# Two attention layers, gated FFN and tanh FFN over sixteen tiles

A Trainium2 kernel in raw Bass, and a series of changes to it. Each change is traced through the code, then its result is given.

The kernel streams sixteen tiles of 512 tokens through a linear-attention layer, a five-matrix gated FFN, a softmax-attention layer with folded weights, and a tanh FFN. Every compute engine walks the same step list: PROLOGUE, FIRST, a `Fori` of 14 trips over PLAN, then LAST and TAIL, so that one trip works on three neighbouring tiles at once. PSUM is two rings of four banks, `ffn_fill` and `att_fill`; the tensor engine raises a bank's `full` semaphore, and the engine that drains the bank raises its `taken` semaphore. `Counts` turns the position in the list into the semaphore value to wait for, adding a per-trip rate inside the loop. The gated FFN's activations are split into float32r high and low parts, and the CHECK steps choose a plain fp32 path if the weights have low bits set.

## The inputs

The reference program's inputs, by name, type and shape:

~~~text
L0_attn_x: float32 [16, 512, 256]
L0_attn_Wq: float32 [256, 256]
L0_attn_bq: float32 [256]
L0_attn_Wk: float32 [256, 256]
L0_attn_Wv: float32 [256, 256]
L0_attn_bv: float32 [256]
L0_attn_Wo: float32 [256, 256]
L0_attn_bo: float32 [256]
L0_ffn_w1_w: float32 [1024, 256]
L0_ffn_w1_s: float32 [1024]
L0_ffn_w2_w: float32 [1024, 256]
L0_ffn_w2_s: float32 [1024]
L0_ffn_h1_w: float32 [1024, 1024]
L0_ffn_h1_s: float32 [1024]
L0_ffn_h2_w: float32 [1024, 1024]
L0_ffn_h2_s: float32 [1024]
L0_ffn_w3_w: float32 [256, 1024]
L0_ffn_w3_s: float32 [256]
L1_attn_w_q: float32 [256, 256]
L1_attn_b_q: float32 [256]
L1_attn_w_k: float32 [256, 256]
L1_attn_b_k: float32 [256]
L1_attn_w_v: float32 [256, 256]
L1_attn_b_v: float32 [256]
L1_attn_w_out: float32 [256, 256]
L1_attn_b_out: float32 [256]
L1_ffn_weight: float32 [256, 256]
L1_ffn_aux_weight1: float32 [256, 256]
L1_ffn_aux_weight2: float32 [256, 256]
L1_ffn_bias: float32 [256]
~~~

## The kernel

This version passes the check below.

~~~python
from contextlib import ExitStack
import numpy as np
import concourse.bass as bass
from concourse import mybir
F32 = mybir.dt.float32
F32R = mybir.dt.float32r
U32 = mybir.dt.uint32
I32 = mybir.dt.int32
ALU = mybir.AluOpType
ACT = mybir.ActivationFunctionType
AX = mybir.AxisListType
P = 128
D = 256
KD = D // P
HID = 1024
KH = HID // P
S = 512
NB = S // P
T = 16
HEAD = 16
HT = S // 2
HB = HT // P
PAIRS = KH // 2
SLOTS = 4
RING = 4
EPS = 1e-5
LOWBITS = 0xFFF
CHUNK = 512
LN = {"ln_stats": 3, "ln_pow": 1, "xn_ready": 1}
ADDS = {
    "U": {"ffn_fill": 2, "hi_ready": 1, "ffn_ready": 1},
    "G": {"ffn_fill": 1, "hi_ready": 1, "ffn_ready": 1},
    "H": {"ffn_fill": 1, "hi_ready": 1, "ffn_ready": 1},
    "W": {"ffn_fill": 1, "b_done": 1},
    "BL": LN,
    "BT": {"ffn_fill": 1, "bt_hi": 1},
    "AL": {**LN, "bias_added": 1, "a_tile": 1},
    "CL": {**LN, "bias_added": 1, "key_bias": 2},
    "CL2": LN,
    "T": {"att_fill": 2},
    "AKV": {"att_fill": 1, "k_silu": 1, "phik_ready": 1},
    "AQ": {"att_fill": 2, "phiq_ready": 2},
    "AS": {"att_fill": 1},
    "AM": {"att_fill": 1},
    "AO": {"att_fill": 2},
    "CV": {"att_fill": 2},
    "CZ": {"att_fill": 2},
    "CS": {"att_fill": 1, "row_max": 2, "exp_bias": 1},
    "CP": {"att_fill": 1},
    "CO": {"att_fill": 1, "inverse": 1},
    "CF": {"att_fill": 4, "tanh_done": 4, "out_ready": 1},
    "PREP": {},
    "FOLD": {"att_fill": 6},
    "CHECK": {"att_fill": 1, "check_low": 0, "check_sum": 0, "check_red": 1},
}
NOT_SEMAPHORES = {"ffn_fill", "att_fill", "a_tile"}
def steps_from(plan):
    steps = []
    for word in plan.split():
        who, _, name = word.rpartition(":")
        kind = "CL2" if name == "CL2" else name.rstrip("0123456789")
        digits = name[len(kind):]
        steps.append((kind, int(digits) if digits else 0, who))
    return steps
PLAN = steps_from("""
    c:CL U0 U1 U2 U3 G0 c:T G1 c:CV c:CZ G2 c:CS0 c:CS1 c:CP0 c:CS2 c:CP1 c:CS3 G3 c:CO0 c:CP2 H0 c:CO1 c:CP3
    H1 c:CO2 c:CO3 c:CL2 H2 BL1 H3 c:T BT1 a:AL W0 c:CF
    U0 a:T U1 a:AKV0 a:AKV1 U2 a:AKV2 a:AKV3 U3 a:AQ G0 G1 a:AS G2 a:AM G3 a:AO H0 n:BL0 H1 H2 H3 n:BT0 W1""")
def only(*whose):
    return [s for s in PLAN if s[2] in whose]
def with_checks(steps, behind):
    out, behind = [], dict(behind)
    for s in steps:
        out.append(s)
        if s[:2] in behind:
            out.append(("CHECK", behind.pop(s[:2]), ""))
    return out
CHECKED = ["w12", "h1", "h2", "w3"]
def total(steps):
    out = {}
    for s in steps:
        for name, n in adds(s).items():
            out[name] = out.get(name, 0) + n
    return out
def adds(step):
    more = dict(ADDS[step[0]])
    if step[0] == "CHECK":
        more["check_low"] = more["check_sum"] = CHECK_CHUNKS[step[1]]
    return more
CHECK_CHUNKS = [2 * KD * HID // CHUNK, KH * HID // CHUNK, KH * HID // CHUNK, KH * D // CHUNK]
class Counts:
    def __init__(self, start, rate=None, it=None):
        self.now, self.rate, self.it = dict(start), rate or {}, it
        self.seen = {}
    def value(self, name, k=0):
        v = self.now.get(name, 0) + k
        r = self.rate.get(name, 0)
        return v if self.it is None or not r else self.it * r + v
    def bank(self, ring, k):
        v = self.now.get(ring, 0) + k
        n, r = v // RING + 1, self.rate.get(ring, 0) // RING
        return v % RING, (n if self.it is None or not r else self.it * r + n)
    def ago(self, ring, kind, j):
        return self.seen[kind, j][ring] - self.now[ring]
    def ahead(self, step):
        self.seen[step[:2]] = dict(self.now)
        for name, n in adds(step).items():
            self.now[name] = self.now.get(name, 0) + n
def before(value):
    return None if isinstance(value, int) and value <= 1 else value - 1
PROLOGUE = steps_from("a:AL PREP a:T a:AKV0 a:AKV1 a:AKV2 a:AKV3 a:AQ a:AS a:AM a:AO n:BL0 n:BT0 FOLD CHECK0 CHECK1")
FIRST = with_checks(only("", "a", "n"), {("G", 1): 2, ("H", 1): 3})
BODY = PLAN
LAST = only("", "c")
TAIL = only("c")
def build(nc, a):
    with ExitStack() as ctx:
        def sb(name, shape, dt=F32):
            return ctx.enter_context(nc.sbuf_tensor(name, shape, dt))
        def sem(name):
            return ctx.enter_context(nc.semaphore(name))
        banks = {r: [ctx.enter_context(nc.psum_tensor(f"{r}_{b}", [P, 512], F32)) for b in range(RING)]
                 for r in ("ffn_fill", "att_fill")}
        w12 = sb("w12", [P, 2, KD, HID], F32R)
        h1 = sb("h1", [P, KH, HID], F32R)
        h2 = sb("h2", [P, KH, HID], F32R)
        w3 = sb("w3", [P, KH, D], F32R)
        checked = [w12[:].rearrange("p a k n -> p (a k n)"), h1[:].rearrange("p k n -> p (k n)"),
                   h2[:].rearrange("p k n -> p (k n)"), w3[:].rearrange("p k n -> p (k n)")]
        wq = sb("wq", [P, KD, D])
        wkv = sb("wkv", [P, KD, 2 * D])
        wo = sb("wo", [P, KD, D])
        wz = sb("wz", [P, KD, D])
        wvo = sb("wvo", [P, KD, D])
        wf = sb("wf", [P, KD, D])
        scales = sb("scales", [P, 4, KH])
        cols = sb("cols", [P, 4, KD])
        half_bq = sb("half_bq", [P, KD])
        z_bias = sb("z_bias", [P, KD + 1])
        rows = sb("rows", [P, 7, D])
        bv_row, bo_row, s3_row, bout_row, fb_row, vb_row, u_row = (rows[:, r, :] for r in range(7))
        ident = sb("ident", [P, P])
        ones = sb("ones", [P, P])
        head_mask = sb("head_mask", [P, P])
        x = sb("x", [P, SLOTS, NB, D])
        xn_b = sb("xn_b", [P, HB, D])
        xt_hi = sb("xt_hi", [P, KD, HT], F32R)
        xt_lo = sb("xt_lo", [P, KD, HT], F32R)
        act_hi = [sb(f"act{n}_hi", [P, KH, HT], F32R) for n in range(2)]
        act_lo = [sb(f"act{n}_lo", [P, KH, HT], F32R) for n in range(2)]
        gated = sb("gated", [P, 2, 2, HT])
        whole = sb("whole", [P, 3, 2, HT])
        w_tmp = xn_b
        xn_a = sb("xn_a", [P, NB, D])
        xn_c = sb("xn_c", [P, NB, D])
        xt = sb("xt", [P, KD, S])
        qz = sb("qz", [P, KD, S])
        kv_a = sb("kv_a", [P, NB, D])
        kv_b = sb("kv_b", [P, NB, D])
        prob = kv_b[:].rearrange("p (r a) d -> p r (a d)", r=2)
        prob_t = sb("prob_t", [P, 2, NB, P])
        kv = sb("kv", [P, KD, P])
        m_sb = sb("m_sb", [P, KD, D])
        st = sb("st", [P, NB, 6])
        xn_of = {"a": xn_a, "c": xn_c}
        mv = sb("mv", [P, NB, 2])
        var_eps = sb("var_eps", [P, NB])
        minus_half = sb("minus_half", [P, NB])
        rstd = sb("rstd", [P, NB])
        cq = sb("cq", [P, 2, NB])
        sm = sb("sm", [P, 5, NB])
        lowsum = sb("lowsum", [P, 16 + 2])
        flag = sb("flag", [P, 4])
        raw = [x[:, 1 + n // 2, 2 * (n % 2):2 * (n % 2) + 2, :] for n in range(6)]
        raw_q, raw_k, raw_v, raw_out, raw_f, raw_a1 = raw
        spare = whole[:].rearrange("p a b n -> p (a b n)")
        raw_a2 = spare[:, 0:512].rearrange("p (k n) -> p k n", k=KD)
        t1 = spare[:, 512:1024].rearrange("p (k n) -> p k n", k=KD)
        bk_wide = spare[:, 1024:1280].rearrange("p (k n) -> p k n", k=KD)
        bv_wide = spare[:, 1280:1536].rearrange("p (k n) -> p k n", k=KD)
        low = prob_t[:].rearrange("p r a b -> p r (a b)").bitcast(U32)
        squares = kv_b[:].rearrange("p a d -> p (a d)")
        full = {r: [sem(f"{r}_full{b}") for b in range(RING)] for r in banks}
        taken = {r: [sem(f"{r}_taken{b}") for b in range(RING)] for r in banks}
        names = sorted({n for added in ADDS.values() for n in added} - NOT_SEMAPHORES)
        s = {n: sem(n) for n in names}
        x_loaded, x_stored = sem("x_loaded"), sem("x_stored")
        a_loaded, c_loaded, small_loaded = sem("a_loaded"), sem("c_loaded"), sem("small_loaded")
        w_bounced = [sem(f"{n}_bounced") for n in CHECKED]
        w_loaded = [sem(f"{n}_loaded") for n in CHECKED]
        consts, wide = sem("consts"), sem("wide")
        start = {}
        phases = []
        for steps in (PROLOGUE, FIRST):
            phases.append(dict(start))
            for n, k in total(steps).items():
                start[n] = start.get(n, 0) + k
        phases.append(dict(start))
        rate = total(BODY)
        for n, k in rate.items():
            start[n] = start.get(n, 0) + k * (T - 2)
        phases.append(dict(start))
        for n, k in total(LAST).items():
            start[n] = start.get(n, 0) + k
        phases.append(dict(start))
        def walk(eng, part):
            def steps_of(steps, counts, slots):
                for step in steps:
                    part(step, counts, slots)
                    counts.ahead(step)
            steps_of(PROLOGUE, Counts(phases[0]), {"a": 0, "n": 0})
            steps_of(FIRST, Counts(phases[1]), {"": 0, "a": 1, "n": 1})
            with eng.Fori(0, T - 2) as it:
                steps_of(BODY, Counts(phases[2], rate, it),
                         {"c": eng.snap(it % SLOTS), "": eng.snap((it + 1) % SLOTS),
                          "a": eng.snap((it + 2) % SLOTS), "n": eng.snap((it + 2) % SLOTS)})
            steps_of(LAST, Counts(phases[3]), {"c": (T - 2) % SLOTS, "": (T - 1) % SLOTS})
            steps_of(TAIL, Counts(phases[4]), {"c": (T - 1) % SLOTS})
        def wait(eng, which, value):
            if value is not None and not (isinstance(value, int) and value <= 0):
                eng.wait_ge(which, value)
        def wait_apart(eng, which, value):
            if isinstance(value, int):
                eng.wait_ge(which, value)
            else:
                register = eng.to_reg(value)
                eng.wait_ge(consts, 7)
                eng.wait_ge(which, register)
        def to_fill(eng, c, ring, k):
            b, n = c.bank(ring, k)
            wait(eng, taken[ring][b], before(n))
            return banks[ring][b], full[ring][b]
        def filled(eng, c, ring, k):
            b, n = c.bank(ring, k)
            eng.wait_ge(full[ring][b], n)
            return banks[ring][b], taken[ring][b]
        def wait_taken(eng, c, ring, k):
            b, n = c.bank(ring, k)
            eng.wait_ge(taken[ring][b], n)
        two = lambda bank: bank[:].rearrange("p (a n) -> p a n", a=2)
        four = lambda bank: bank[:].rearrange("p (a n) -> p a n", a=4)
        row2 = lambda row: row[:, None, :].broadcast_to([P, 2, D])
        block = ctx.enter_context(nc.Block())
        x_in = a["L0_attn_x"].rearrange("t (b p) d -> t p b d", p=P)
        x_out = a["out"].rearrange("t (b p) d -> t p b d", p=P)
        def km(name):
            return a[name].rearrange("(k p) n -> p k n", p=P)
        @block.sync
        def _(sp):
            sp.dma_start(x[:, 0], x_in[0]).then_inc(x_loaded, 16)
            sp.dma_start(wkv[:, :, 0:D], km("wk0T")).then_inc(a_loaded, 16)
            sp.dma_start(wkv[:, :, D:2 * D], km("wv0T")).then_inc(a_loaded, 16)
            sp.dma_start(wq[:], km("wq0T")).then_inc(a_loaded, 16)
            sp.dma_start(wo[:], km("wo0T")).then_inc(a_loaded, 16)
            for n, name in enumerate(("bq0", "b_q", "b_k", "b_v")):
                sp.dma_start(cols[:, n, :], a[name]).then_inc(small_loaded, 16)
            for n, name in enumerate(("s1", "s2", "s_h1", "s_h2")):
                sp.dma_start(scales[:, n, :], a[name]).then_inc(small_loaded, 16)
            for n, name in enumerate(("L0_attn_bv", "L0_attn_bo", "L0_ffn_w3_s", "L1_attn_b_out", "L1_ffn_bias")):
                sp.dma_start(rows[:, n, :], a[name].rearrange("(o n) -> o n", o=1).broadcast_to([P, D]))\
                  .then_inc(small_loaded, 16)
            parts = [[("w1T", w12[:, 0]), ("w2T", w12[:, 1])], [("h1T", h1[:])], [("h2T", h2[:])], [("w3T", w3[:])]]
            def bounce(layer):
                for name, _ in parts[layer]:
                    sp.dma_start(a["scratch_" + name], a[name]).then_inc(w_bounced[layer], 16)
            def land(layer):
                sp.wait_ge(w_bounced[layer], 16 * len(parts[layer]))
                for name, tile in parts[layer]:
                    sp.dma_start(tile.bitcast(F32), a["scratch_" + name].rearrange("(k p) n -> p k n", p=P))\
                      .then_inc(w_loaded[layer], 16)
            bounce(0)
            for tile, name in ((raw_q, "L1_attn_w_q"), (raw_k, "L1_attn_w_k"), (raw_v, "L1_attn_w_v"),
                               (raw_out, "woutT"), (raw_f, "wfT"), (raw_a1, "L1_ffn_aux_weight1"),
                               (raw_a2, "L1_ffn_aux_weight2")):
                sp.dma_start(tile, km(name)).then_inc(c_loaded, 16)
            bounce(1)
            land(0)
            bounce(2)
            land(1)
            bounce(3)
            land(2)
            land(3)
            c = Counts(phases[0])
            for step in PROLOGUE:
                if step[0] == "FOLD":
                    wait_taken(sp, c, "att_fill", 5)
                c.ahead(step)
            for t in range(1, SLOTS):
                sp.dma_start(x[:, t], x_in[t]).then_inc(x_loaded, 16)
                sp.wait_ge(x_loaded, 16 * (t + 1))
            with sp.Fori(0, T - SLOTS) as t:
                slot = sp.snap(t % SLOTS)
                sp.wait_ge(s["out_ready"], t + 1)
                sp.dma_start(x_out[t], x[:, slot]).then_inc(x_stored, 16)
                wait_apart(sp, x_stored, 16 * t + 16)
                wait_apart(sp, x_loaded, 16 * t + 16 * SLOTS)
                sp.dma_start(x[:, slot], x_in[t + SLOTS]).then_inc(x_loaded, 16)
            for t in range(T - SLOTS, T):
                sp.wait_ge(s["out_ready"], t + 1)
                sp.dma_start(x_out[t], x[:, t % SLOTS]).then_inc(x_stored, 16)
            sp.wait_ge(x_stored, 16 * T)
        @block.gpsimd
        def _(pool):
            pool.memset(ident[:], 0.0).then_inc(consts, 1)
            pool.memset(head_mask[:], 1.0).then_inc(consts, 1)
            pool.memset(ones[:], 1.0).then_inc(consts, 1)
            pool.memset(minus_half[:], -0.5).then_inc(consts, 1)
            pool.wait_ge(consts, 4)
            pool.affine_select(out=ident[:], in_=ident[:], compare_op=ALU.not_equal, fill=1.0, base=0,
                               pattern=[[-1, P]], channel_multiplier=1).then_inc(consts, 1)
            hm = head_mask[:].rearrange("p (g r) -> p g r", r=HEAD)
            pool.affine_select(out=hm, in_=hm, compare_op=ALU.is_ge, fill=0.0, base=0,
                               pattern=[[-HEAD, P // HEAD], [0, HEAD]], channel_multiplier=1).then_inc(consts, 1)
            pool.wait_ge(consts, 6)
            pool.affine_select(out=hm, in_=hm, compare_op=ALU.is_ge, fill=0.0, base=HEAD - 1,
                               pattern=[[HEAD, P // HEAD], [0, HEAD]], channel_multiplier=-1).then_inc(consts, 1)
            def add_bias(c, xs, bias_row):
                pool.wait_ge(small_loaded, 16 * 13)
                wait_apart(pool, s["xn_ready"], c.value("xn_ready", 1))
                for b in range(0, NB, 2):
                    last = pool.tensor_tensor(xs[:, b:b + 2, :], xs[:, b:b + 2, :], row2(bias_row), ALU.add)
                last.then_inc(s["bias_added"], 1)
            def inverse_deviation(c, nb):
                wait_apart(pool, s["ln_stats"], c.value("ln_stats", 3))
                pool.tensor_tensor(rstd[:, :nb], var_eps[:, :nb], minus_half[:, :nb], ALU.pow)\
                    .then_inc(s["ln_pow"], 1)
            def part(step, c, slots):
                kind, j, who = step
                if kind in ("AL", "CL", "CL2", "BL"):
                    inverse_deviation(c, HB if kind == "BL" else NB)
                    if kind in ("AL", "CL"):
                        add_bias(c, x[:, slots[who]], bo_row if kind == "AL" else bout_row)
                elif kind == "U":
                    n = c.now.get("ffn_ready", 0)
                    pool.wait_ge(s["hi_ready"], c.value("hi_ready", 1))
                    blocks = slice(2 * j, 2 * j + 2)
                    pool.tensor_tensor(act_lo[0][:, blocks], whole[:, n % 3], act_hi[0][:, blocks].bitcast(F32),
                                       ALU.subtract).then_inc(s["ffn_ready"], 1)
                elif kind == "CF":
                    for b in range(NB):
                        wait_apart(pool, s["tanh_done"], c.value("tanh_done", b + 1))
                        xb = x[:, slots[who], b, :]
                        last = pool.tensor_tensor(xb, xb, xn_c[:, b, :], ALU.add)
                    last.then_inc(s["out_ready"], 1)
            walk(pool, part)
        @block.vector
        def _(dve):
            def layernorm(c, xs, xn, nb):
                for b in range(nb):
                    last = dve.bn_stats(st[:, b, :], xs[:, b, :])
                last.then_inc(s["ln_stats"], 1)
                wait_apart(dve, s["ln_stats"], c.value("ln_stats", 1))
                for b in range(nb):
                    last = dve.bn_aggr(mv[:, b, :], st[:, b, :])
                last.then_inc(s["ln_stats"], 1)
                dve.wait_ge(s["ln_stats"], c.value("ln_stats", 2))
                dve.tensor_scalar(var_eps[:, :nb], mv[:, :nb, 1], EPS, None, ALU.add).then_inc(s["ln_stats"], 1)
                dve.wait_ge(s["ln_pow"], c.value("ln_pow", 1))
                for b in range(nb):
                    last = dve.tensor_scalar(xn[:, b, :], xs[:, b, :], mv[:, b, 0:1], rstd[:, b:b + 1],
                                             ALU.subtract, ALU.mult)
                last.then_inc(s["xn_ready"], 1)
            def part(step, c, slots):
                kind, j, who = step
                if kind == "AL":
                    wait_apart(dve, x_loaded, c.value("a_tile", 1) * 16)
                    layernorm(c, x[:, slots[who]], xn_a, NB)
                elif kind == "CL":
                    wait_apart(dve, s["b_done"], c.value("b_done"))
                    layernorm(c, x[:, slots[who]], xn_c, NB)
                    dve.wait_ge(s["xn_ready"], c.value("xn_ready", 1))
                    for b in range(NB):
                        last = dve.tensor_tensor_reduce(kv_a[:, b, :], xn_c[:, b, :], u_row, 1.0, 0.0,
                                                        ALU.mult, ALU.add, cq[:, 0, b:b + 1])
                    last.then_inc(s["key_bias"], 1)
                    dve.wait_ge(s["key_bias"], c.value("key_bias", 1))
                    dve.tensor_scalar(cq[:, 1, :], cq[:, 0, :], z_bias[:, KD:KD + 1], None, ALU.add)\
                       .then_inc(s["key_bias"], 1)
                elif kind == "CL2":
                    b, n = c.bank("att_fill", -1)
                    wait_apart(dve, taken["att_fill"][b], n)
                    layernorm(c, x[:, slots[who]], xn_c, NB)
                elif kind == "BL":
                    xs = x[:, slots[who]]
                    if j == 0:
                        b, n = c.bank("att_fill", -1)
                        wait_apart(dve, taken["att_fill"][b], n)
                    layernorm(c, xs[:, HB * j:HB * j + HB], xn_b, HB)
                elif kind == "T":
                    bank, out = filled(dve, c, "att_fill", 1)
                    dve.tensor_copy(xt[:, 1, :], bank[:]).then_inc(out, 1)
                elif kind == "BT":
                    bank, out = filled(dve, c, "ffn_fill", 0)
                    dve.wait_ge(s["bt_hi"], c.value("bt_hi", 1))
                    dve.tensor_tensor(xt_lo[:], two(bank), xt_hi[:].bitcast(F32), ALU.subtract).then_inc(out, 1)
                elif kind == "U":
                    n = c.now.get("ffn_ready", 0)
                    wait_taken(dve, c, "ffn_fill", 0)
                    bank, out = filled(dve, c, "ffn_fill", 1)
                    wait(dve, s["ffn_ready"], c.value("ffn_ready", -2))
                    for o in range(2):
                        last = dve.scalar_tensor_tensor(whole[:, n % 3, o, :], two(bank)[:, o, :],
                                                        scales[:, 1, 2 * j + o:2 * j + o + 1],
                                                        gated[:, j % 2, o, :], ALU.mult, ALU.mult)
                    last.then_inc(out, 1)
                    wait_taken(dve, c, "ffn_fill", 1)
                    dve.tensor_copy(act_hi[0][:, 2 * j:2 * j + 2], whole[:, n % 3]).then_inc(s["hi_ready"], 1)
                elif kind in ("G", "H"):
                    n, dst, blocks = c.now.get("ffn_ready", 0), 1 if kind == "G" else 0, slice(2 * j, 2 * j + 2)
                    wait_taken(dve, c, "ffn_fill", 0)
                    dve.tensor_copy(act_hi[dst][:, blocks], whole[:, n % 3]).then_inc(s["hi_ready"], 1)
                    dve.wait_ge(s["hi_ready"], c.value("hi_ready", 1))
                    dve.tensor_tensor(act_lo[dst][:, blocks], whole[:, n % 3], act_hi[dst][:, blocks].bitcast(F32),
                                      ALU.subtract).then_inc(s["ffn_ready"], 1)
                elif kind == "W":
                    bank, out = filled(dve, c, "ffn_fill", 0)
                    dve.tensor_tensor(w_tmp[:], two(bank), row2(s3_row), ALU.mult).then_inc(out, 1)
                    wait_taken(dve, c, "ffn_fill", 0)
                    xs = x[:, slots[who], HB * j:HB * j + HB, :]
                    dve.tensor_tensor(xs, xs, w_tmp[:], ALU.add).then_inc(s["b_done"], 1)
                elif kind == "AKV":
                    dve.wait_ge(s["k_silu"], c.value("k_silu", 1))
                    bank, out = filled(dve, c, "att_fill", 0)
                    dve.tensor_tensor(kv_b[:, j, :], bank[:, D:2 * D], bv_row, ALU.add).then_inc(out, 1)
                    dve.tensor_scalar(kv_a[:, j, :], kv_a[:, j, :], 1.0, None, ALU.add).then_inc(s["phik_ready"], 1)
                elif kind == "AQ":
                    for k in range(KD):
                        wait_taken(dve, c, "att_fill", k)
                        dve.tensor_scalar(qz[:, k, :], qz[:, k, :], 1.0, None, ALU.add).then_inc(s["phiq_ready"], 1)
                elif kind == "AS":
                    bank, out = filled(dve, c, "att_fill", 0)
                    dve.tensor_tensor(kv[:], four(bank)[:, 0:2, :], head_mask[:, None, :].broadcast_to([P, 2, P]),
                                      ALU.mult).then_inc(out, 1)
                elif kind == "AO":
                    dve.wait_ge(s["bias_added"], c.value("bias_added"))
                    for g in range(2):
                        bank, out = filled(dve, c, "att_fill", g)
                        xs = x[:, slots[who], 2 * g:2 * g + 2, :]
                        dve.tensor_tensor(xs, two(bank), xs, ALU.add).then_inc(out, 1)
                elif kind == "CV":
                    for g in range(2):
                        bank, out = filled(dve, c, "att_fill", g)
                        dve.tensor_tensor(kv_a[:, 2 * g:2 * g + 2, :], two(bank), row2(vb_row), ALU.add).then_inc(out, 1)
                elif kind == "CS":
                    bank, _ = filled(dve, c, "att_fill", 0)
                    q = slice(j, j + 1)
                    dve.tensor_reduce(sm[:, 0, q], bank[:], AX.X, ALU.max).then_inc(s["row_max"], 1)
                    dve.wait_ge(s["row_max"], c.value("row_max", 1))
                    dve.scalar_tensor_tensor(sm[:, 1, q], sm[:, 0, q], cq[:, 1, q], cq[:, 1, q],
                                             ALU.add, ALU.subtract).then_inc(s["row_max"], 1)
                    dve.wait_ge(s["row_max"], c.value("row_max", 2))
                    dve.tensor_scalar(sm[:, 2, q], sm[:, 1, q], -float(D) ** -0.5, None, ALU.mult)\
                       .then_inc(s["exp_bias"], 1)
                elif kind == "CO":
                    q = slice(j, j + 1)
                    bank, out = filled(dve, c, "att_fill", 0)
                    dve.reciprocal(sm[:, 4, q], sm[:, 3, q]).then_inc(s["inverse"], 1)
                    dve.wait_ge(s["inverse"], c.value("inverse", 1))
                    dve.wait_ge(s["bias_added"], c.value("bias_added"))
                    xs = x[:, slots[who], j, :]
                    dve.scalar_tensor_tensor(xs, bank[:, 0:D], sm[:, 4, q], xs, ALU.mult, ALU.add).then_inc(out, 1)
                elif kind == "CF":
                    for b in range(NB):
                        bank, out = filled(dve, c, "att_fill", b)
                        dve.tensor_tensor(xn_c[:, b, :], bank[:, 0:D], fb_row, ALU.add).then_inc(out, 1)
                elif kind == "PREP":
                    dve.wait_ge(small_loaded, 16 * 13)
                    dve.wait_ge(consts, 7)
                    dve.tensor_scalar(half_bq[:], cols[:, 0, :], 0.5, None, ALU.mult).then_inc(wide, 1)
                elif kind == "FOLD":
                    for k in range(KD):
                        dve.tensor_scalar(bk_wide[:, k, :], ones[:], cols[:, 2, k:k + 1], None, ALU.mult)\
                           .then_inc(wide, 1)
                        dve.tensor_scalar(bv_wide[:, k, :], ones[:], cols[:, 3, k:k + 1], None, ALU.mult)\
                           .then_inc(wide, 1)
                    for n, dst in enumerate((t1, wz[:], wvo[:])):
                        bank, out = filled(dve, c, "att_fill", n)
                        dve.tensor_copy(dst, two(bank)).then_inc(out, 1)
                    bank, out = filled(dve, c, "att_fill", 3)
                    dve.tensor_copy(z_bias[:], bank[:, 0:KD + 1]).then_inc(out, 1)
                    bank, out = filled(dve, c, "att_fill", 4)
                    dve.tensor_copy(rows[:, 5:7, :], two(bank)).then_inc(out, 1)
                    bank, out = filled(dve, c, "att_fill", 5)
                    dve.tensor_copy(wf[:], two(bank)).then_inc(out, 1)
                elif kind == "CHECK":
                    chunks = CHECK_CHUNKS[j]
                    dve.wait_ge(w_loaded[j], 16 * (2 if j == 0 else 1))
                    words = checked[j].bitcast(U32)
                    done = c.now.get("check_low", 0)
                    def low_bits(n, r):
                        dve.tensor_scalar(low[:, r, :], words[:, bass.ds(n * (2 * CHUNK) + r * CHUNK, CHUNK)],
                                          LOWBITS, None, ALU.bitwise_and).then_inc(s["check_low"], 1)
                    for r in range(2):
                        low_bits(0, r)
                    with dve.Fori(1, chunks // 2) as n:
                        for r in range(2):
                            dve.wait_ge(s["check_sum"], n * 2 + (done + r - 1))
                            low_bits(n, r)
                    dve.wait_ge(s["check_sum"], c.value("check_sum", chunks))
                    dve.tensor_reduce(lowsum[:, 16:17], lowsum[:, 0:chunks], AX.X, ALU.add).then_inc(s["check_red"], 1)
                    bank, out = filled(dve, c, "att_fill", 0)
                    dve.tensor_copy(flag[:, j:j + 1], bank[:, 0:1]).then_inc(out, 1)
            walk(dve, part)
        @block.scalar
        def _(act):
            def part(step, c, slots):
                kind, j, who = step
                if kind == "T":
                    bank, out = filled(act, c, "att_fill", 0)
                    act.activation(xt[:, 0, :], bank[:], ACT.Copy).then_inc(out, 1)
                elif kind == "BT":
                    bank, _ = filled(act, c, "ffn_fill", 0)
                    act.activation(xt_hi[:], two(bank), ACT.Copy).then_inc(s["bt_hi"], 1)
                elif kind == "U":
                    if j >= 2:
                        wait_taken(act, c, "ffn_fill", -3)
                    bank, out = filled(act, c, "ffn_fill", 0)
                    for o in range(2):
                        last = act.activation(gated[:, j % 2, o, :], two(bank)[:, o, :], ACT.Silu,
                                              scale=scales[:, 0, 2 * j + o:2 * j + o + 1])
                    last.then_inc(out, 1)
                elif kind in ("G", "H"):
                    n = c.now.get("ffn_ready", 0)
                    act.wait_ge(s["ffn_ready"], c.value("ffn_ready", -2))
                    bank, out = filled(act, c, "ffn_fill", 0)
                    layer = 2 if kind == "G" else 3
                    for o in range(2):
                        last = act.activation(whole[:, n % 3, o, :], two(bank)[:, o, :], ACT.Gelu,
                                              scale=scales[:, layer, 2 * j + o:2 * j + o + 1])
                    last.then_inc(out, 1)
                elif kind == "AKV":
                    bank, _ = filled(act, c, "att_fill", 0)
                    act.activation(kv_a[:, j, :], bank[:, 0:D], ACT.Silu, scale=HEAD ** -0.25)\
                       .then_inc(s["k_silu"], 1)
                elif kind == "AQ":
                    act.wait_ge(wide, 1)
                    for k in range(KD):
                        bank, out = filled(act, c, "att_fill", k)
                        act.activation(qz[:, k, :], bank[:], ACT.Silu, bias=half_bq[:, k:k + 1],
                                       scale=HEAD ** -0.25).then_inc(out, 1)
                elif kind == "AM":
                    bank, out = filled(act, c, "att_fill", 0)
                    act.activation(m_sb[:], two(bank), ACT.Copy).then_inc(out, 1)
                elif kind == "CZ":
                    for k in range(KD):
                        bank, out = filled(act, c, "att_fill", k)
                        act.activation(qz[:, k, :], bank[:], ACT.Identity, bias=z_bias[:, k:k + 1]).then_inc(out, 1)
                elif kind == "CS":
                    bank, out = filled(act, c, "att_fill", 0)
                    act.wait_ge(s["exp_bias"], c.value("exp_bias", 1))
                    q = slice(j, j + 1)
                    act.activation(prob[:, j % 2, :], bank[:], ACT.Exp, bias=sm[:, 2, q], scale=float(D) ** -0.5,
                                   accum_out=sm[:, 3, q]).then_inc(out, 1)
                elif kind == "CP":
                    bank, out = filled(act, c, "att_fill", 0)
                    act.activation(prob_t[:, j % 2], four(bank), ACT.Copy).then_inc(out, 1)
                elif kind == "CF":
                    for b in range(NB):
                        wait_taken(act, c, "att_fill", b)
                        act.activation(xn_c[:, b, :], xn_c[:, b, :], ACT.Tanh).then_inc(s["tanh_done"], 1)
                elif kind == "CHECK":
                    done = c.now.get("check_low", 0)
                    with act.Fori(0, CHECK_CHUNKS[j] // 2) as n:
                        for r in range(2):
                            act.wait_ge(s["check_low"], n * 2 + (done + r + 1))
                            act.activation(squares[:, r * CHUNK:(r + 1) * CHUNK], low[:, r, :], ACT.Square,
                                           accum_out=lowsum[:, bass.ds(n * 2 + r, 1)]).then_inc(s["check_sum"], 1)
            walk(act, part)
        @block.tensor
        def _(pe):
            flags = {}
            def product(out, pairs):
                for n, (lhsT, rhs) in enumerate(pairs):
                    last = pe.matmul(out, lhsT, rhs, start=n == 0, stop=n == len(pairs) - 1)
                return last
            def ffn_products(layer, emit):
                with pe.If(flags[layer] != 0):
                    emit(lambda ap: ap.bitcast(F32))
                with pe.Else():
                    emit(lambda ap: ap)
            def hidden(c, layer, weights, src, j):
                bank, done = to_fill(pe, c, "ffn_fill", 0)
                def emit(view):
                    for k in range(KH):
                        if j == 0 and k % 2 == 0:
                            pe.wait_ge(s["ffn_ready"], c.value("ffn_ready", k // 2 + 1 - PAIRS))
                        for o in range(2):
                            w = weights[:, k, (2 * j + o) * P:(2 * j + o + 1) * P]
                            for half, moving in enumerate((act_hi[src], act_lo[src])):
                                last = pe.matmul(two(bank)[:, o, :], view(w), view(moving[:, k, :]),
                                                 start=k == 0 and o == 0 and half == 0,
                                                 stop=k == KH - 1 and half == 1, skip_group_check=True)
                    last.then_inc(done, 1)
                ffn_products(layer, emit)
            def part(step, c, slots):
                kind, j, who = step
                if kind == "T":
                    pe.wait_ge(s["xn_ready"], c.value("xn_ready"))
                    for k in range(KD):
                        bank, done = to_fill(pe, c, "att_fill", k)
                        for b in range(NB):
                            last = pe.transpose(four(bank)[:, b, :], xn_of[who][:, b, k * P:(k + 1) * P], ident[:])
                        last.then_inc(done, 1)
                elif kind == "BT":
                    pe.wait_ge(s["xn_ready"], c.value("xn_ready"))
                    bank, done = to_fill(pe, c, "ffn_fill", 0)
                    for k in range(KD):
                        for b in range(HB):
                            last = pe.transpose(two(bank)[:, k, b * P:(b + 1) * P],
                                                xn_b[:, b, k * P:(k + 1) * P], ident[:])
                    last.then_inc(done, 1)
                elif kind == "U":
                    if j == 0:
                        wait_taken(pe, c, "ffn_fill", -1 if c.it is None and c.now["ffn_fill"] == 1 else -2)
                    a_bank, a_done = to_fill(pe, c, "ffn_fill", 0)
                    b_bank, b_done = to_fill(pe, c, "ffn_fill", 1)
                    def emit(view):
                        for which, (bank, done) in enumerate(((a_bank, a_done), (b_bank, b_done))):
                            for o in range(2):
                                cols_o = slice((2 * j + o) * P, (2 * j + o + 1) * P)
                                last = product(two(bank)[:, o, :],
                                               [(view(w12[:, which, k, cols_o]), view(moving[:, k, :]))
                                                for k in range(KD) for moving in (xt_hi, xt_lo)])
                            last.then_inc(done, 1)
                    ffn_products(0, emit)
                elif kind == "G":
                    hidden(c, 1, h1, 0, j)
                elif kind == "H":
                    hidden(c, 2, h2, 1, j)
                elif kind == "W":
                    bank, done = to_fill(pe, c, "ffn_fill", 0)
                    def emit(view):
                        for k in range(KH):
                            if k % 2 == 0:
                                pe.wait_ge(s["ffn_ready"], c.value("ffn_ready", k // 2 + 1 - PAIRS))
                            for b in range(HB):
                                for half, part_of in enumerate((act_hi[0], act_lo[0])):
                                    last = pe.matmul(two(bank)[:, b, :], view(part_of[:, k, b * P:(b + 1) * P]),
                                                     view(w3[:, k, :]), start=k == 0 and b == 0 and half == 0,
                                                     stop=k == KH - 1 and half == 1, skip_group_check=True)
                        last.then_inc(done, 1)
                    ffn_products(3, emit)
                elif kind == "AKV":
                    if j == 0:
                        for k in range(KD):
                            wait_taken(pe, c, "att_fill", k - 2)
                        if c.it is None:
                            pe.wait_ge(a_loaded, 16 * 4)
                    bank, done = to_fill(pe, c, "att_fill", 0)
                    product(bank[:], [(xt[:, k, j * P:(j + 1) * P], wkv[:, k, :]) for k in range(KD)])\
                        .then_inc(done, 1)
                elif kind == "AQ":
                    for o in range(KD):
                        bank, done = to_fill(pe, c, "att_fill", o)
                        product(bank[:], [(wq[:, k, o * P:(o + 1) * P], xt[:, k, :]) for k in range(KD)])\
                            .then_inc(done, 1)
                elif kind == "AS":
                    pe.wait_ge(s["phik_ready"], c.value("phik_ready"))
                    bank, done = to_fill(pe, c, "att_fill", 0)
                    for g in range(KD):
                        cols_g = slice(g * P, (g + 1) * P)
                        last = product(four(bank)[:, g, :],
                                       [(kv_b[:, b, cols_g], kv_a[:, b, cols_g]) for b in range(NB)])
                    last.then_inc(done, 1)
                elif kind == "AM":
                    wait_taken(pe, c, "att_fill", -1)
                    bank, done = to_fill(pe, c, "att_fill", 0)
                    for g in range(KD):
                        last = product(two(bank)[:, g, :], [(kv[:, g, :], wo[:, g, :])])
                    last.then_inc(done, 1)
                elif kind == "AO":
                    wait_taken(pe, c, "att_fill", -1)
                    pe.wait_ge(s["phiq_ready"], c.value("phiq_ready"))
                    for g in range(2):
                        bank, done = to_fill(pe, c, "att_fill", g)
                        for b in range(2):
                            tok = slice((2 * g + b) * P, (2 * g + b + 1) * P)
                            last = product(two(bank)[:, b, :], [(qz[:, k, tok], m_sb[:, k, :]) for k in range(KD)])
                        last.then_inc(done, 1)
                elif kind == "CV":
                    for k in range(KD):
                        wait_taken(pe, c, "att_fill", c.ago("att_fill", "T", 0) + k)
                    for g in range(2):
                        bank, done = to_fill(pe, c, "att_fill", g)
                        for b in range(2):
                            tok = slice((2 * g + b) * P, (2 * g + b + 1) * P)
                            last = product(two(bank)[:, b, :], [(xt[:, k, tok], wvo[:, k, :]) for k in range(KD)])
                        last.then_inc(done, 1)
                elif kind == "CZ":
                    for o in range(KD):
                        bank, done = to_fill(pe, c, "att_fill", o)
                        product(bank[:], [(wz[:, k, o * P:(o + 1) * P], xt[:, k, :]) for k in range(KD)])\
                            .then_inc(done, 1)
                elif kind == "CS":
                    if j == 0:
                        for k in range(KD):
                            wait_taken(pe, c, "att_fill", c.ago("att_fill", "CZ", 0) + k)
                    bank, done = to_fill(pe, c, "att_fill", 0)
                    product(bank[:], [(qz[:, k, j * P:(j + 1) * P], xt[:, k, :]) for k in range(KD)])\
                        .then_inc(done, 1)
                elif kind == "CP":
                    wait_taken(pe, c, "att_fill", c.ago("att_fill", "CS", j))
                    bank, done = to_fill(pe, c, "att_fill", 0)
                    for b in range(NB):
                        last = pe.transpose(four(bank)[:, b, :], prob[:, j % 2, b * P:(b + 1) * P], ident[:])
                    last.then_inc(done, 1)
                elif kind == "CO":
                    if j == 0:
                        for g in range(2):
                            wait_taken(pe, c, "att_fill", c.ago("att_fill", "CV", 0) + g)
                    wait_taken(pe, c, "att_fill", c.ago("att_fill", "CP", j))
                    bank, done = to_fill(pe, c, "att_fill", 0)
                    product(bank[:, 0:D], [(prob_t[:, j % 2, b, :], kv_a[:, b, :]) for b in range(NB)])\
                        .then_inc(done, 1)
                elif kind == "CF":
                    for k in range(KD):
                        wait_taken(pe, c, "att_fill", c.ago("att_fill", "T", 0) + k)
                    for b in range(NB):
                        bank, done = to_fill(pe, c, "att_fill", b)
                        product(bank[:, 0:D], [(xt[:, k, b * P:(b + 1) * P], wf[:, k, :]) for k in range(KD)])\
                            .then_inc(done, 1)
                elif kind == "FOLD":
                    pe.wait_ge(c_loaded, 16 * 7)
                    pe.wait_ge(wide, 5)
                    blk = lambda o: slice(o * P, (o + 1) * P)
                    for n, (left, right) in enumerate(((raw_a1, raw_f), (raw_q, raw_k), (raw_v, raw_out))):
                        bank, done = to_fill(pe, c, "att_fill", n)
                        for o in range(KD):
                            last = product(two(bank)[:, o, :], [(left[:, k, blk(o)], right[:, k, :]) for k in range(KD)])
                        last.then_inc(done, 1)
                    bank, done = to_fill(pe, c, "att_fill", 3)
                    for o in range(KD):
                        product(bank[:, o:o + 1], [(raw_k[:, k, blk(o)], cols[:, 1, k:k + 1]) for k in range(KD)])
                    product(bank[:, KD:KD + 1], [(bk_wide[:, k, :], cols[:, 1, k:k + 1]) for k in range(KD)])\
                        .then_inc(done, 1)
                    bank, done = to_fill(pe, c, "att_fill", 4)
                    product(two(bank)[:, 0, :], [(bv_wide[:, k, :], raw_out[:, k, :]) for k in range(KD)])
                    product(two(bank)[:, 1, :], [(bk_wide[:, k, :], raw_q[:, k, :]) for k in range(KD)])\
                        .then_inc(done, 1)
                    wait_taken(pe, c, "att_fill", 0)
                    bank, done = to_fill(pe, c, "att_fill", 5)
                    for o in range(KD):
                        last = product(two(bank)[:, o, :], [(t1[:, k, blk(o)], raw_a2[:, k, :]) for k in range(KD)])
                    last.then_inc(done, 1)
                elif kind == "CHECK":
                    pe.wait_ge(s["check_red"], c.value("check_red", 1))
                    bank, done = to_fill(pe, c, "att_fill", 0)
                    product(bank[:, 0:1], [(ones[:], lowsum[:, 16:17])]).then_inc(done, 1)
                    wait_taken(pe, c, "att_fill", 0)
                    flags[j] = pe.value_load(flag[0:1, j:j + 1].bitcast(I32))
            pe.wait_ge(consts, 7)
            walk(pe, part)
def kernel(**inputs):
    import concourse.bacc as bacc
    from concourse.bass_utils import run_bass_kernel_spmd
    def t(name):
        return np.ascontiguousarray(np.asarray(inputs[name]).T)
    def columns(name):
        return np.ascontiguousarray(np.asarray(inputs[name]).reshape(-1, P).T)
    given = {
        "wq0T": t("L0_attn_Wq"), "wk0T": t("L0_attn_Wk"), "wv0T": t("L0_attn_Wv"), "wo0T": t("L0_attn_Wo"),
        "bq0": columns("L0_attn_bq"), "b_q": columns("L1_attn_b_q"), "b_k": columns("L1_attn_b_k"),
        "b_v": columns("L1_attn_b_v"), "s1": columns("L0_ffn_w1_s"), "s2": columns("L0_ffn_w2_s"),
        "s_h1": columns("L0_ffn_h1_s"), "s_h2": columns("L0_ffn_h2_s"),
        "w1T": t("L0_ffn_w1_w"), "w2T": t("L0_ffn_w2_w"), "h1T": t("L0_ffn_h1_w"), "h2T": t("L0_ffn_h2_w"),
        "w3T": t("L0_ffn_w3_w"), "woutT": t("L1_attn_w_out"), "wfT": t("L1_ffn_weight"),
    }
    for name in ("L0_attn_x", "L0_attn_bv", "L0_attn_bo", "L0_ffn_w3_s", "L1_attn_w_q", "L1_attn_w_k",
                 "L1_attn_w_v", "L1_attn_b_out", "L1_ffn_aux_weight1", "L1_ffn_aux_weight2", "L1_ffn_bias"):
        given[name] = np.ascontiguousarray(inputs[name])
    nc = bacc.Bacc("TRN2", target_bir_lowering=False, num_devices=1)
    arrays, args = {}, {}
    for name, array in given.items():
        arrays["in_" + name] = array
        args[name] = nc.dram_tensor("in_" + name, array.shape, F32, kind="ExternalInput").ap()
    for name in ("w1T", "w2T", "h1T", "h2T", "w3T"):
        args["scratch_" + name] = nc.dram_tensor("scratch_" + name, given[name].shape, F32, kind="Internal").ap()
    args["out"] = nc.dram_tensor("out_0", (T, S, D), F32, kind="ExternalOutput").ap()
    build(nc, args)
    r = run_bass_kernel_spmd(nc, [arrays], core_ids=[0])
    return r.results[0]["out_0"]
~~~

## The check

Each version is built for the chip and then run in the instruction-level simulator with its race detector on. The run must end, and the outputs must be finite and agree with the reference within bounds. A version can fail by a data race (a PSUM bank conflict among them), a semaphore race, a deadlock, NaN or inf, wrong values, a read of memory that it has not written, or a refusal by the build. The simulator fills memory that was never written with NaN and refuses most reads of bytes that still belong to an earlier tile.

## Change 1, to the kernel above

~~~diff
--- before.py
+++ after.py
@@ -63,9 +63,10 @@
         steps.append((kind, int(digits) if digits else 0, who))
     return steps
 PLAN = steps_from("""
-    c:CL U0 U1 U2 U3 G0 c:T G1 c:CV c:CZ G2 c:CS0 c:CS1 c:CP0 c:CS2 c:CP1 c:CS3 G3 c:CO0 c:CP2 H0 c:CO1 c:CP3
-    H1 c:CO2 c:CO3 c:CL2 H2 BL1 H3 c:T BT1 a:AL W0 c:CF
-    U0 a:T U1 a:AKV0 a:AKV1 U2 a:AKV2 a:AKV3 U3 a:AQ G0 G1 a:AS G2 a:AM G3 a:AO H0 n:BL0 H1 H2 H3 n:BT0 W1""")
+    c:CL U0 U1 U2 U3 G0 c:T G1 c:CV c:CZ G2 c:CS0 c:CS1 G3 c:CP0 c:CS2 H0 c:CO0 c:CP1 c:CS3 H1
+    c:CO1 c:CP2 BL1 H2 c:CO2 c:CP3 H3 c:CO3 BT1 c:CL2 W0
+    U0 c:T U1 c:CF U2 a:AL U3 G0 a:T G1 a:AKV0 a:AKV1 G2 a:AKV2 a:AKV3 a:AQ G3 a:AS H0 a:AM H1 a:AO n:BL0
+    H2 H3 n:BT0 W1""")
 def only(*whose):
     return [s for s in PLAN if s[2] in whose]
 def with_checks(steps, behind):
~~~

The change reorders PLAN, interleaving the c: and a: attention steps differently with the U, G, H, W, BL and BT steps and placing c:CF ahead of a:AL. Two things are to be checked: whether each wait computed through `c.ago` in the att_fill ring still covers the fill it names at its new distance, and whether prob, prob_t, kv_a and xt are fully read before later steps overwrite them.

Numbered from the trip's first `c:T`, the `att_fill` fills are T 0–1, CV 2–3, CZ 4–5, CS 6, 7, 9, 12, CP 8, 11, 14, 16, CO 10, 13, 15, 17, T 18–19, CF 20–23 and `a:T` 24–25. `ago` is the recorded count minus the current one, so `wait_taken` recovers the named fill's own bank and ordinal. CP1 looks back 4, CP2 looks back 5, and CO0 looks back 8 to CV. A taken count only grows, and a trip still has 36 fills, nine per bank, so every such wait covers its fill.

`prob` and `prob_t` have two slots. CP0 precedes CS2 and CP1 precedes CS3, and the scalar engine passes CP's `filled` wait before rewriting that `prob` slot. CO0 precedes CP2 and CO1 precedes CP3; matmuls complete in program order (the Trainium skill, "TensorE: Matmul & The Clock Gate"), so CP's full count implies that `prob_t` was read.

CS3 at 12 precedes the second `c:T`. CO3 and CF precede `a:T`, whose fills gate the copies into `xt`, and AKV's writes to `kv_a` wait for fills from 26 on.

Verdict: it passes the check.

Result: the version passed the check.

## Change 2, to the kernel above

~~~diff
--- before.py
+++ after.py
@@ -462,7 +462,7 @@
                 elif kind == "CF":
                     for b in range(NB):
                         bank, out = filled(dve, c, "att_fill", b)
-                        dve.tensor_tensor(xn_c[:, b, :], bank[:, 0:D], fb_row, ALU.add).then_inc(out, 1)
+                        dve.tensor_tensor(xn_a[:, b, :], bank[:, 0:D], fb_row, ALU.add).then_inc(out, 1)
                 elif kind == "PREP":
                     dve.wait_ge(small_loaded, 16 * 13)
                     dve.wait_ge(consts, 7)
~~~

The change makes the vector engine's bias add in CF write its result to xn_a instead of xn_c. Two things are to be checked: whether xn_a still holds AL's normalized tile when a:T transposes it, and whether the tanh and the gpsimd add in CF read the buffer that the bias add wrote.

PLAN runs `a:AL W0 c:CF U0 a:T`. AL writes its tile to `xn_a`, and CF's add now overwrites `xn_a[:, b, :]` for b = 0 to 3 before `a:T`. On the tensor engine `a:T` waits for `c.value("xn_ready")`, whose last counted increment is AL's, ahead of CF. Its other wait comes from `to_fill`. In trip 0 the loop's fills start at 34, so CF holds 54–57 on banks 2, 3, 0, 1, and `a:T` starts at 58 on bank 2. That wait needs fill 54 taken, which is the add for b = 0. The add for b = 1 drains fill 55 on bank 3, and no wait reaches it before the k = 0 transposes read `xn_a[:, 1]`. That read races with the vector write.

The tanh still works in place on `xn_c`, and the gpsimd add reads `xn_c`, which holds the tanh of CL2's tile. The bias-added product never reaches its own tile's output. This second fault gives finite wrong values that only the final comparison would show, whereas the race stands already in trip 0.

Verdict: it fails with a data race.

Result: the version failed with a data race.

~~~text
RaceCondition: Single-core race (core 0)
READ(xn_a) without proper synchronization with prior op WRITE(xn_a) which is DVE instruction #313, but this READ is only synchronized with DVE instructions through #312.
Prior Instruction I-1183 : DVE TensorTensor wait:S[att_fill_full3]>=R[DVE_tmp_1100] out=[dt.float32@xn_a_set+256:[[1024, 128], [1, 256]]] in=[dt.float32@att_fill_3_set:[[512, 128], [1, 256]], dt.float32@rows_set+1024:[[1792, 128], [1, 256]]] op=AluOpType.add  update:S[att_fill_taken3]++1
Current Instruction I-5151 :  PE Matmult out=[dt.float32@att_fill_2_set+128:[[512, 128], [1, 128]]] in=[dt.float32@ident_set:[[128, 128], [1, 128]], dt.float32@xn_a_set+256:[[1024, 128], [1, 128]]] start_tensor_calc=True stop_tensor_calc=True is_transpose=True tile_size=(128, 128) tile_position=(0, 0) 
~~~

## Change 3, to the kernel above

~~~diff
--- before.py
+++ after.py
@@ -557,7 +557,7 @@
                 elif kind == "CF":
                     for b in range(NB):
                         wait_taken(act, c, "att_fill", b)
-                        act.activation(xn_c[:, b, :], xn_c[:, b, :], ACT.Tanh).then_inc(s["tanh_done"], 1)
+                        act.activation(xn_a[:, b, :], xn_a[:, b, :], ACT.Tanh).then_inc(s["tanh_done"], 1)
                 elif kind == "CHECK":
                     done = c.now.get("check_low", 0)
                     with act.Fori(0, CHECK_CHUNKS[j] // 2) as n:
@@ -599,7 +599,7 @@
                     for k in range(KD):
                         bank, done = to_fill(pe, c, "att_fill", k)
                         for b in range(NB):
-                            last = pe.transpose(four(bank)[:, b, :], xn_of[who][:, b, k * P:(k + 1) * P], ident[:])
+                            last = pe.transpose(four(bank)[:, b, :], xn_a[:, b, k * P:(k + 1) * P], ident[:])
                         last.then_inc(done, 1)
                 elif kind == "BT":
                     pe.wait_ge(s["xn_ready"], c.value("xn_ready"))
~~~

The change makes the tanh in CF read and write xn_a, and makes every T step transpose xn_a whichever tile it serves. Two things are to be checked: whether the c:T transposes read the buffer that CL and CL2 wrote, and whether the tanh in CF works on the buffer that the vector engine's bias add fills and the gpsimd add reads.

CL and CL2 write `xn_c`, while `c:T` now transposes `xn_a`. In trip 0 `xn_a` holds the tile that FIRST's AL wrote, and the `xn_ready` wait counts that step. The read is ordered and finite but takes the wrong tile, a fault that shows only when outputs are compared.

The bias add fills `xn_c` and the gpsimd add reads `xn_c`, but the tanh now rewrites `xn_a` in place. PLAN runs `a:AL W0 c:CF U0 a:T`, so that tile is the one AL has just written for `a:T`. In trip 0 CF's fills are 54–57 and `a:T` starts at 58, so fill 54 and fill 58 share bank 2. The tanh for b = 0 waits for fill 54 taken. `a:T` waits for `xn_ready`, raised by the vector engine, and `to_fill` makes it wait for fill 54 taken as well. One vector increment releases both.

`tanh_done` is waited for only by gpsimd. Nothing orders the scalar engine's write of `xn_a[:, 0]` against the tensor engine's transpose of it, so the two race in the first trip, before any output comparison.

Verdict: it fails with a data race.

Result: the version failed with a data race.

~~~text
RaceCondition: Single-core race (core 0)
READ(xn_a) without proper synchronization with prior op WRITE(xn_a) which is Activation instruction #149, but this READ is only synchronized with Activation instructions through #148.
Prior Instruction I-2050 : ACT Activation wait:S[att_fill_taken2]>=R[Activation_tmp_2040] out=[dt.float32@xn_a_set:[[1024, 128], [1, 256]]] in=[dt.float32@xn_a_set:[[1024, 128], [1, 256]], 0, 1, 0] func=ActivationFunctionType.Tanh  update:S[tanh_done]++1
Current Instruction I-5150 :  PE Matmult wait:S[att_fill_taken2]>=R[PE_tmp_5091] out=[dt.float32@att_fill_2_set:[[512, 128], [1, 128]]] in=[dt.float32@ident_set:[[128, 128], [1, 128]], dt.float32@xn_a_set:[[1024, 128], [1, 128]]] start_tensor_calc=True stop_tensor_calc=True is_transpose=True tile_size=(128, 128) tile_position=(0, 0) 
~~~
